# Slot 0 of the expert rows built on TensorE by one-hot selection from the on-chip conditioned rows, with the surrounding schedule rearranged

A Trainium2 kernel in raw Bass, reviewed for correctness before it was run.

## The reference

~~~python
import numpy as np
import jax
import jax.numpy as jnp
def _softmax(x, axis=-1):
    return jax.nn.softmax(x, axis=axis)
def _gelu(x):
    return jax.nn.gelu(x, approximate=True)
def _silu(x):
    return jax.nn.silu(x)
def _sigmoid(x):
    return jax.nn.sigmoid(x)
def _layernorm(x, axis=-1, eps=1e-05):
    m = jnp.mean(x, axis=axis, keepdims=True)
    v = jnp.var(x, axis=axis, keepdims=True)
    return (x - m) / jnp.sqrt(v + eps)
def _scatter_add(tgt, idx, src, axis=0):
    return tgt.at[idx].add(src)
def _segment_sum(src, seg, n):
    return jax.ops.segment_sum(src, seg, n)
kernel_name = 'mk_adaln_ffn_d1_seqx_r8_f2ea4c'
def setup_inputs(seed: int=0):
    np.random.seed(seed)
    _w = jnp.asarray
    def _rec_inputs():
        import jax
        import jax.numpy as jnp
        _rk = jax.random.key(seed)
        x = -7.109e-05 + 0.9999 * jax.random.normal(jax.random.fold_in(_rk, 1), (32, 32, 256), jnp.float32)
        _lenS = 32 - jax.random.randint(jax.random.fold_in(_rk, 7), (32,), 0, max(1, 32 // 4) + 1, jnp.int32)
        _lenS2 = 32 - jax.random.randint(jax.random.fold_in(_rk, 8), (32,), 0, max(1, 32 // 4) + 1, jnp.int32)
        itok_B_0_6 = jax.random.randint(jax.random.fold_in(_rk, 11), (32,), 0, 7, jnp.int32)
        return (x, itok_B_0_6)
    x, itok_B_0_6 = _rec_inputs()
    def _L0_cond_setup():
        import jax, jax.numpy as jnp
        import numpy as np
        B, T, D_IN, D_OUT = (16, 256, 256, 256)
        N_ADAPTERS, RANK = (8, 16)
        key = jax.random.key(seed)
        k_x, k_w, k_a, k_b, k_s, k_idx = jax.random.split(key, 6)
        x = jax.random.normal(k_x, (B, T, D_IN), dtype=jnp.float32)
        W = jax.random.normal(k_w, (D_OUT, D_IN), dtype=jnp.float32) * (1.0 / np.sqrt(D_IN))
        A = jax.random.normal(k_a, (N_ADAPTERS, RANK, D_IN), dtype=jnp.float32) * 0.02
        Bm = jax.random.normal(k_b, (N_ADAPTERS, D_OUT, RANK), dtype=jnp.float32) * 0.02
        scalings = jnp.ones((N_ADAPTERS,), dtype=jnp.float32)
        adapter_idx = jax.random.randint(k_idx, (B,), 0, N_ADAPTERS, dtype=jnp.int32)
        return {'x': x, 'W': W, 'A': A, 'Bm': Bm, 'scalings': scalings, 'adapter_idx': adapter_idx}
    _L0_cond_all = _L0_cond_setup()
    _L0_cond_in = {k: v for k, v in _L0_cond_all.items() if k in ('W', 'A', 'Bm', 'scalings')}
    del _L0_cond_all
    def _L0_ffn_setup():
        import jax, jax.numpy as jnp
        import numpy as np
        _Q_IN = 128
        _LUT_MIN = -128
        _Q_OUT = 1 << 16
        _TOP_K = 2
        _EXP_LUT = (jnp.exp(jnp.arange(_LUT_MIN, 1, dtype=jnp.float32) / _Q_IN) * _Q_OUT).astype(jnp.int32)
        def softmax_integer(logits):
            li = jnp.round(logits.astype(jnp.float32) * _Q_IN).astype(jnp.int32)
            shifted = jnp.clip(li - li.max(axis=-1, keepdims=True), _LUT_MIN, None)
            exp_vals = _EXP_LUT[shifted - _LUT_MIN]
            exp_sum = jnp.clip(exp_vals.sum(axis=-1, keepdims=True), 1, None)
            return exp_vals.astype(jnp.float32) / exp_sum.astype(jnp.float32)
        key = jax.random.key(seed)
        k0, k1, k2, k3, k4 = jax.random.split(key, 5)
        B, S, H, I, E = (4, 256, 256, 704, 8)
        x = jax.random.normal(k0, (B, S, H), dtype=jnp.float32)
        w_gate = jax.random.normal(k1, (E, H), dtype=jnp.float32) * 0.02
        w1 = jax.random.normal(k2, (E, I, H), dtype=jnp.float32) * 0.02
        w2 = jax.random.normal(k3, (E, H, I), dtype=jnp.float32) * 0.02
        w3 = jax.random.normal(k4, (E, I, H), dtype=jnp.float32) * 0.02
        return {'x': x, 'w_gate': w_gate, 'w1': w1, 'w2': w2, 'w3': w3}
    _L0_ffn_all = _L0_ffn_setup()
    _L0_ffn_in = {k: v for k, v in _L0_ffn_all.items() if k in ('w_gate', 'w1', 'w2', 'w3')}
    del _L0_ffn_all
    return {'x': x, 'itok_B_0_6': itok_B_0_6, 'L0_cond_W': _L0_cond_in['W'], 'L0_cond_A': _L0_cond_in['A'], 'L0_cond_Bm': _L0_cond_in['Bm'], 'L0_cond_scalings': _L0_cond_in['scalings'], 'L0_ffn_w_gate': _L0_ffn_in['w_gate'], 'L0_ffn_w1': _L0_ffn_in['w1'], 'L0_ffn_w2': _L0_ffn_in['w2'], 'L0_ffn_w3': _L0_ffn_in['w3']}
def reference(x, itok_B_0_6, L0_cond_W, L0_cond_A, L0_cond_Bm, L0_cond_scalings, L0_ffn_w_gate, L0_ffn_w1, L0_ffn_w2, L0_ffn_w3):
    import jax
    import jax.numpy as jnp
    def _L0_cond_ref(x, W, A, Bm, scalings, adapter_idx):
        import jax, jax.numpy as jnp
        import numpy as np
        B, T, D_IN, D_OUT = (16, 256, 256, 256)
        N_ADAPTERS, RANK = (8, 16)
        H = jnp.einsum('btd,od->bto', x, W)
        A_b = A[adapter_idx]
        B_b = Bm[adapter_idx]
        s_b = scalings[adapter_idx]
        xa = jnp.einsum('btd,brd->btr', x, A_b)
        delta = jnp.einsum('btr,bor->bto', xa, B_b)
        delta = jax.lax.stop_gradient(delta * s_b[:, None, None])
        return H + delta
    def _L0_ffn_ref(x, w_gate, w1, w2, w3):
        import jax, jax.numpy as jnp
        import numpy as np
        _Q_IN = 128
        _LUT_MIN = -128
        _Q_OUT = 1 << 16
        _TOP_K = 2
        _EXP_LUT = (jnp.exp(jnp.arange(_LUT_MIN, 1, dtype=jnp.float32) / _Q_IN) * _Q_OUT).astype(jnp.int32)
        def softmax_integer(logits):
            li = jnp.round(logits.astype(jnp.float32) * _Q_IN).astype(jnp.int32)
            shifted = jnp.clip(li - li.max(axis=-1, keepdims=True), _LUT_MIN, None)
            exp_vals = _EXP_LUT[shifted - _LUT_MIN]
            exp_sum = jnp.clip(exp_vals.sum(axis=-1, keepdims=True), 1, None)
            return exp_vals.astype(jnp.float32) / exp_sum.astype(jnp.float32)
        orig_shape = x.shape
        H = orig_shape[-1]
        xf = x.reshape(-1, H)
        T = xf.shape[0]
        E = w_gate.shape[0]
        router_logits = xf @ w_gate.T
        routing_weights = softmax_integer(router_logits)
        top_w, top_i = jax.lax.top_k(routing_weights, _TOP_K)
        top_w = top_w / top_w.sum(axis=-1, keepdims=True)
        combine = jnp.zeros((T, E), xf.dtype).at[jnp.arange(T)[:, None], top_i].add(top_w)
        out = jnp.zeros_like(xf)
        for e in range(E):
            h = jax.nn.silu(xf @ w1[e].T) * (xf @ w3[e].T)
            out = out + combine[:, e:e + 1] * (h @ w2[e].T)
        return out.reshape(orig_shape)
    x = x + _L0_ffn_ref(_L0_cond_ref(x, L0_cond_W, L0_cond_A, L0_cond_Bm, L0_cond_scalings, itok_B_0_6), L0_ffn_w_gate, L0_ffn_w1, L0_ffn_w2, L0_ffn_w3)
    return x
_drawn_inputs = setup_inputs
def setup_inputs(seed=0):
    import zlib
    import numpy as np
    out = dict(_drawn_inputs(seed))
    spreads = {'L0_cond_scalings': (1.0, 0.6)}
    factors = {'L0_cond_A': 8.0, 'L0_cond_Bm': 8.0}
    for name, (base, spread) in spreads.items():
        noise = np.random.default_rng([zlib.crc32(name.encode()), seed]).standard_normal(out[name].shape)
        drawn = base * np.exp(spread * noise) if base else spread * noise
        out[name] = jnp.asarray(drawn.astype(out[name].dtype))
    for name, factor in factors.items():
        out[name] = (out[name] * factor).astype(out[name].dtype)
    return out
~~~

## The kernel before

This version passed the check below.

Parts that the change does not touch are left out, as marked.

~~~python
from contextlib import ExitStack
import concourse.bass as bass
from concourse import mybir
P = 128
TOKENS = 1024
DIM = 256
KC = DIM // P
HALF = 512
HALVES = TOKENS // HALF
BATCH, SEQ = 32, 32
ADAPTERS, RANK = 8, 16
EXPERTS = 8
HIDDEN = 704
FULL = HIDDEN // P
TAIL = HIDDEN - FULL * P
TILES = TOKENS // P
PAIRS = EXPERTS // 2
TOP = 2
ITEM_COLS = 2 * KC * P
TAILS_AT = FULL * ITEM_COLS
DOWN_AT = TAILS_AT + KC * 2 * TAIL
W_COLS = DOWN_AT + FULL * DIM
STACK_AT = W_COLS
HI_COLS = W_COLS + DIM
SLOT_COLS = HI_COLS + W_COLS
RING = 4
RING_SHIFT = 2
PIECES = [slice(0, 2 * ITEM_COLS), slice(2 * ITEM_COLS, DOWN_AT), slice(DOWN_AT, W_COLS)]
HI_PIECES = [PIECES[0], PIECES[1], slice(DOWN_AT, HI_COLS)]
RAW_LOADS = [16, 16, 48]
PK_A = 0
PK_W = PK_A + KC * P
PK_B = PK_W + KC * DIM
PK_G = PK_B + DIM
PK_S = PK_G + KC * EXPERTS
PK_COLS = PK_S + 1
SLOTS = (TOP * TOKENS + EXPERTS * (P - 1)) // P
STEPS = 3
ITEMS = SLOTS * STEPS
WIDTH = [4 * P, 4 * P, 3 * P]
UNITS = [2 * P, 2 * P, P + TAIL]
CHOICES = TOP * TILES
SELECTED = 1
GU_BANKS = 4
HBUFS = 3
WARM_UP = 11
DIRECT = 3
SENT = SLOTS - DIRECT
KEEP_WARM = 16
PER_WORD = 6
WORDS = (SLOTS + 1) // PER_WORD
BITS = 4
GATHERED = [(0, 4), (4, 6), (6, 10), (10, 14), (14, 18), (18, 21), (21, SLOTS), (SLOTS, SLOTS)]
SCATTERED = {4: (0, 2), 5: (2, 4), 6: (4, 5), 7: (5, 7)}
PACE = 42
SHARES_AT = ITEMS - 15
SHARES_BEHIND = 15
STAGED = 1
STAGED_LOW = 3
Q_IN = 128.0
LUT_MIN = -128.0
EXP_POLY = [1.2659316303564871e-11, 9.735014572243017e-09, 6.169693278934574e-06,
            0.0031588352285325527, 1.2130615711212158, 310.5437927246094, 39749.59375]
KEY_OFFSET = 8.0 * (1 - LUT_MIN / 2)
ROUND_SIGNED = 1.5 * 2.0 ** 23
ROUND_POSITIVE = 2.0 ** 23
ALU = mybir.AluOpType
ACT = mybir.ActivationFunctionType
# ... lines 69 to 74 left out
AX_X = mybir.AxisListType.X
def moe_kernel(nc, x_dram, pack_dram, idx_dram, w_dram, wtail_dram, comb_dram, out_dram):
    c_dram = nc.dram_tensor("cond_rows", (TOKENS, DIM), F32, kind="Internal").ap()
    y_dram = nc.dram_tensor("expert_rows", (TOP * TOKENS + SLOTS * P, DIM), F32, kind="Internal").ap()
    share_dram = nc.dram_tensor("shares", (P * TOP * TILES, 1), F32, kind="Internal").ap()
    with ExitStack() as ctx:
        def sb(name, shape, dt=F32):
            return ctx.enter_context(nc.sbuf_tensor(name, shape, dt))
        def ps(name):
            return ctx.enter_context(nc.psum_tensor(name, [P, HALF], F32))
        def sem(name):
            return ctx.enter_context(nc.semaphore(name))
        zeros = sb("zeros", [P, P], F32R)
        ident = sb("ident", [P, P])
        before = sb("before", [P, P], F16)
        ones = sb("ones", [P, P], F16)
        iota_r = sb("iota_r", [P, P, CHOICES], U16)
        iota_s = sb("iota_s", [P, SLOTS + 1, CHOICES], U16)
        token_id = sb("token_id", [P, CHOICES], F16)
        spare_row = sb("spare_row", [P, SLOTS + 1])
        slot_no = sb("slot_no", [1, SLOTS + 1, EXPERTS])
        tie = sb("tie", [P, TILES * EXPERTS])
        lower = sb("lower", [P, EXPERTS, EXPERTS])
        rt = sb("rt", [P, 5, TILES * EXPERTS])
        rs = sb("rs", [P, 4, TILES])
        picked = sb("picked", [P, TILES + 1, EXPERTS], F16)
        mask = sb("mask", [P, TOP, TILES * EXPERTS])
        masked = sb("masked", [P, TOP, TILES * EXPERTS])
        filled = sb("filled", [P, EXPERTS])
        based = sb("based", [P, EXPERTS, EXPERTS])
        base_of = sb("base_of", [P, EXPERTS])
        ends = sb("ends", [P, EXPERTS])
        ends_i = sb("ends_i", [P, EXPERTS], I32)
        at_slot = sb("at_slot", [1, SLOTS + 1, EXPERTS])
        slot_f = sb("slot_f", [1, SLOTS + 1])
        slot_w = sb("slot_w", [1, SLOTS + 1])
        words_f = sb("words_f", [1, WORDS])
        words = sb("words", [1, WORDS], I32)
        digits = sb("digits", [1, SLOTS + 1])
        pos = sb("pos", [P, CHOICES], U16)
        row_of = sb("row_of", [P, CHOICES], U16)
# ... lines 116 to 143 left out
        with ExitStack() as early:
            def sb_early(name, shape, dt=F32):
                return early.enter_context(nc.sbuf_tensor(name, shape, dt))
# ... lines 147 to 156 left out
            b_t = sb_early("b_t", [P, KC, P])
            c_rows = sb_early("c_rows", [P, TILES, DIM])
            g_both = sb_early("g_both", [P, KC + 1, P], F32R)
            logits = sb_early("logits", [P, TOKENS])
        with ExitStack() as under:
            at_low = ((STAGED_LOW + RING_SHIFT) % RING) * SLOT_COLS + HI_COLS
            under.enter_context(nc.sbuf_tensor("under_raw_low", [P, at_low], F32))
            raw_low = under.enter_context(nc.sbuf_tensor("raw_low", [P, W_COLS], F32))
        w_all = sb("w_all", [P, RING * SLOT_COLS], F32R)
        y_back = rows[:, 0:TOP * TILES, :].rearrange("p (k t) d -> p k t d", k=TOP)
        x_back = raw[:, 0:KC * TOKENS].rearrange("p (c t) -> p c t", c=KC)
        out_sb = raw[:, KC * TOKENS:2 * KC * TOKENS].rearrange("p (c t) -> p c t", c=KC)
        here = ((EXPERTS // 2 + RING_SHIFT) % RING) * SLOT_COLS
        hot_out = w_all[:, here:here + DIRECT * TOKENS].rearrange("p (l t) -> p l t", l=DIRECT)
        here += DIRECT * TOKENS
        y_hi = w_all[:, here:here + DIRECT * DIM].rearrange("p (l d) -> p l d", l=DIRECT)
        here += DIRECT * DIM
        y_lo = w_all[:, here:here + DIRECT * DIM].rearrange("p (l d) -> p l d", l=DIRECT)
        tokens = iota_r[:, 0:TOKENS // CHOICES, :].rearrange("p a b -> p (a b)")
        gu = [ps(f"gu{i}") for i in range(GU_BANKS)]
        ht = [ps(f"ht{i}") for i in range(2)]
        ya = ps("ya")
        xt = ps("xt")
        x_in = [sem(f"x_in{i}") for i in range(3)]
        pack_a_in = sem("pack_a_in")
# ... lines 182 to 201 left out
        logits_out = sem("logits_out")
        logits_done = sem("logits_done")
        c_done = sem("c_done")
        c_out = sem("c_out")
        c_stored = sem("c_stored")
        dve_step = sem("dve_step")
        picked_ready = sem("picked_ready")
        ranks_done = sem("ranks_done")
        hot_ready = sem("hot_ready")
        src_done = sem("src_done")
        src_ready = sem("src_ready")
        dst_done = sem("dst_done")
        dst_ready = sem("dst_ready")
        slots_ready = sem("slots_ready")
        rows_in = [sem(f"rows_in{s}") for s in range(SLOTS)]
        whi_ready = sem("whi_ready")
        stage_in = [sem(f"stage_in{k}") for k in range(len(PIECES))]
        raw_low_in = [sem(f"raw_low_in{k}") for k in range(len(PIECES))]
        raw_free = [sem(f"raw_free{k}") for k in range(len(PIECES) - 1)]
        w_ready = sem("w_ready")
        whi_step = sem("whi_step")
        ring_free = sem("ring_free")
        xt_done = sem("xt_done")
        xs_hi_ready = sem("xs_hi_ready")
        xs_lo_ready = sem("xs_lo_ready")
# ... lines 227 to 270 left out
            return 0 if e in (STAGED, STAGED_LOW) else e - (e > STAGED) - (e > STAGED_LOW)
        LOW_HALF = slice(0, TAIL)
        def step_of(i):
            return i // STEPS, i % STEPS
        c_bank = [gu[t // 2][:, (t % 2) * DIM:(t % 2 + 1) * DIM] for t in range(TILES)]
        g_at = ya[:, 256:256 + (KC + 1) * EXPERTS]
        logits_at = [ya[:, :], xt[:, :]]
        turned_logits = ht[0][:, 0:2 * TILES * EXPERTS]
        rank_cols = TILES * EXPERTS
        src_at, occ_at, second_at = 128, 256, 256 + SLOTS + 1
        block = ctx.enter_context(nc.Block())
        @block.sync
        def _(sp):
            for kc in range(KC):
                sp.dma_start(x[:, kc, 0:HALF], x_dram[:, kc, 0:HALF]).then_inc(x_in[kc], 16)
            sp.dma_start(x[:, :, HALF:], x_dram[:, :, HALF:]).then_inc(x_in[2], 16)
            def raw_weights(e):
                landed = landed_of(e)
                for k, cols in enumerate(PIECES):
                    if turn_of(e) and k < 2:
                        sp.wait_ge(raw_free[k], turn_of(e))
                    elif turn_of(e):
                        sp.wait_ge(w_ready, in_raw_before(e) + 1)
                    sp.dma_start(from_raw(e)[:, cols], w_dram[e, :, cols]).then_inc(landed[k], 16)
                for half in range(2):
                    sp.dma_start(raw_tail(e, slice(half * TAIL, (half + 1) * TAIL)),
                                 wtail_dram[e // 2, (e % 2) * TAIL:(e % 2 + 1) * TAIL, :]).then_inc(landed[2], 16)
            raw_weights(0)
            raw_weights(1)
            sp.wait_ge(rows_in[1], 16)
            raw_weights(2)
            raw_weights(STAGED_LOW)
            sp.dma_start(y_dram[0:TOP * TOKENS, :].rearrange("(p r) (h d) -> p (r h) d", p=P, h=KC),
                         as_f32(zeros[:, :]).unsqueeze(1).broadcast_to(
                             [P, TOP * TILES * KC, P])).then_inc(rows_zeroed, 16)
            for e in range(4, EXPERTS):
                raw_weights(e)
            sp.wait_ge(w_ready, EXPERTS)
            sp.dma_start(x_back, x_dram[:, :, :]).then_inc(x_back_in, 16)
            sp.wait_ge(scattered, 16 * SENT)
            back = y_dram[0:TOP * TOKENS, :].rearrange("(k t p) d -> k p t d", k=TOP, p=P)
            for b in range(TILES // 2):
                for k in range(TOP):
                    sp.dma_start(y_back[:, k, 2 * b:2 * b + 2, :],
                                 back[k, :, 2 * b:2 * b + 2, :]).then_inc(y_in[b], 16)
            for b in range(KC * HALVES):
                sp.wait_ge(out_ready, b + 1)
                h, c = b // KC, b % KC
                sp.dma_start(out_dram[:, c, tok_of(h)], out_sb[:, c, tok_of(h)]).then_inc(out_stored, 16)
            sp.wait_ge(out_stored, 16 * KC * HALVES)
        @block.gpsimd
        def _(pool):
            nc.gpsimd.memset(as_f32(zeros[:, :]), 0.0).then_inc(zeros_ready, 1)
            nc.gpsimd.memset(as_f32(g_both[:, :, :]), 0.0).then_inc(zeros_ready, 1)
            nc.gpsimd.memset(ident[:, :], 0.0).then_inc(pool_step, 1)
            nc.gpsimd.memset(before[:, :], 1.0).then_inc(pool_step, 1)
            nc.gpsimd.memset(lower[:, :, :], float(P)).then_inc(pool_step, 1)
            nc.gpsimd.iota(adapter_i[:, :], [[0, 1]], base=0, channel_multiplier=1)
            pool.wait_ge(pool_step, 3)
            nc.gpsimd.affine_select(out=ident[:, :], in_=ident[:, :], compare_op=ALU.not_equal, fill=1.0, base=0,
                                    pattern=[[-1, P]], channel_multiplier=1).then_inc(consts_ready, 1)
            nc.gpsimd.affine_select(out=before[:, :], in_=before[:, :], compare_op=ALU.is_gt, fill=0.0, base=0,
                                    pattern=[[1, P]], channel_multiplier=-1)
            nc.gpsimd.affine_select(out=lower[:, :, :], in_=lower[:, :, :], compare_op=ALU.is_gt, fill=0.0, base=0,
                                    pattern=[[1, EXPERTS], [-1, EXPERTS]], channel_multiplier=0)
            nc.gpsimd.memset(ones[:, :], 1.0)
            for e in range(EXPERTS):
                nc.gpsimd.memset(tie[:, :].rearrange("p (t e) -> p t e", e=EXPERTS)[:, :, e:e + 1],
                                 KEY_OFFSET + EXPERTS - 1 - e)
            nc.gpsimd.iota(iota_r[:, :, :], [[1, P], [0, CHOICES]], base=0, channel_multiplier=0,
                           allow_small_or_imprecise_dtypes=True)
            nc.gpsimd.iota(iota_s[:, :, :], [[1, SLOTS + 1], [0, CHOICES]], base=0, channel_multiplier=0,
                           allow_small_or_imprecise_dtypes=True)
            nc.gpsimd.iota(token_id[:, :], [[0, TOP], [P, TILES]], base=0, channel_multiplier=1,
                           allow_small_or_imprecise_dtypes=True)
            nc.gpsimd.iota(spare_row[:, :], [[P, SLOTS + 1]], base=TOP * TOKENS, channel_multiplier=1,
                           allow_small_or_imprecise_dtypes=True)
            for i in range(PER_WORD):
                nc.gpsimd.memset(digits[:, :].rearrange("p (w i) -> p w i", i=PER_WORD)[:, :, i:i + 1],
                                 float(1 << (BITS * i)))
            nc.gpsimd.iota(slot_no[:, :, :], [[1, SLOTS + 1], [0, EXPERTS]], base=0, channel_multiplier=0,
                           allow_small_or_imprecise_dtypes=True).then_inc(consts_ready, 1)
            def gather(s):
                nc.gpsimd.indirect_dma_start(
                    out=rows[:, s, :], out_offset=None, in_=c_dram[:, :],
                    in_offset=bass.IndirectOffsetOnAxis(ap=src_i[:, s:s + 1], axis=0)).then_inc(rows_in[s], 16)
            def low(e, k):
                cols = PIECES[k]
                return nc.gpsimd.tensor_tensor(lo_part(e, cols), from_raw(e)[:, cols], as_f32(hi_part(e, cols)),
                                               ALU.subtract)
            def gathered_beside(e, k):
# ... lines 362 to 395 left out
            for e in range(RING, EXPERTS):
# ... lines 397 to 401 left out
                def high(k):
                    pool.wait_ge(raw_in[k], RAW_LOADS[k] * (turn_of(e) + 1))
                    nc.gpsimd.tensor_copy(hi_part(e, HI_PIECES[k]), raw[:, HI_PIECES[k]]).then_inc(whi_step, 1)
                high(0)
                for k in range(len(PIECES)):
# ... lines 407 to 416 left out
            nc.gpsimd.iota(tokens, [[1, TOKENS]], base=0, channel_multiplier=0,
                           allow_small_or_imprecise_dtypes=True).then_inc(pool_step, 1)
            for s in range(SCATTERED[EXPERTS - 1][1], SENT):
                pool.wait_ge(hid_done, s + PACE)
# ... lines 421 to 430 left out
            for l in range(DIRECT):
                nc.gpsimd.tensor_scalar(hot_out[:, l, :], tokens, place[:, l:l + 1], None,
                                        ALU.is_equal).then_inc(places_ready, 1)
        @block.scalar
        def _(act):
# ... lines 436 to 448 left out
            def c_copy(b):
                act.wait_ge(c_done, b + 1)
                copy(c_rows[:, 2 * b:2 * b + 2, :].rearrange("p t d -> p (t d)"), gu[b][:, :]).then_inc(c_out, 1)
                act.wait_ge(c_out, b + 1)
                act.dma_start(c_dram.rearrange("(t p) d -> p t d", p=P)[:, 2 * b:2 * b + 2, :],
                              c_rows[:, 2 * b:2 * b + 2, :]).then_inc(c_stored, 16)
            act.wait_ge(pack_a_in, 16)
            copy(pk_hi[:, 0:PK_W], pack[:, 0:PK_W]).then_inc(pk_hi_ready, 1)
# ... lines 457 to 461 left out
            act.wait_ge(turned, 1)
            copy(w_t[:, :, :, :].rearrange("p a b c -> p (a b c)"), xt[:, :]).then_inc(turned_out, 1)
            act.wait_ge(turned, 2)
            copy(b_t[:, :, :].rearrange("p a b -> p (a b)"), gu[3][:, 0:DIM]).then_inc(turned_out, 1)
            act.wait_ge(xa_masked, 1)
            copy(xa_hi[0][:, :], xa[0][:, :]).then_inc(xa_hi_ready, 1)
# ... lines 468 to 475 left out
            for h in range(HALVES):
                act.wait_ge(logits_made, h + 1)
                copy(logits[:, tok_of(h)], logits_at[h]).then_inc(logits_out, 1)
            expert_hi(0, 1)
            c_copy(0)
# ... lines 481 to 499 left out
            def slot_hi(s):
                act.wait_ge(xt_done, s + 1)
                copy(xs_hi[s % 2][:, :], xt[:, 0:DIM]).then_inc(xs_hi_ready, 1)
            def hidden_hi(i):
                act.wait_ge(ht_done, i + 1)
# ... lines 505 to 537 left out
        def _(dve):
            steps = [0]
            def chain(ins):
                steps[0] += 1
                ins.then_inc(dve_step, 1)
                dve.wait_ge(dve_step, steps[0])
            def beside(ins):
                steps[0] += 1
                ins.then_inc(dve_step, 1)
# ... lines 547 to 555 left out
            def mask_part(h):
                dve.wait_ge(xa_done, h + 1)
                nc.vector.tensor_tensor(
                    xa[h][:, :].rearrange("p (b s) -> p b s", s=SEQ),
                    ht[h][:, :].rearrange("p (b s) -> p b s", s=SEQ),
                    adapter_mask[:, h * nb:(h + 1) * nb].unsqueeze(2).broadcast_to([P, nb, SEQ]),
                    ALU.mult).then_inc(xa_masked, 1)
            def xa_lo_part(h):
                dve.wait_ge(xa_hi_ready, h + 1)
# ... lines 565 to 591 left out
            first_lo(1).then_inc(raw_free[0], 1)
            def full(i):
                return rt[:, i, :]
            def by_tile(ap):
                return ap.rearrange("p (t e) -> p t e", e=EXPERTS)
            def spread(i):
# ... lines 598 to 617 left out
            chain(nc.vector.tensor_tensor(by_tile(mask[:, 1, :]), by_tile(full(key)), spread(key_2), ALU.is_equal))
            chain(nc.vector.tensor_scalar(full(poly), full(z), EXP_POLY[0], None, ALU.mult))
            for c in EXP_POLY[1:-1]:
                chain(nc.vector.scalar_tensor_tensor(full(poly), full(poly), c, full(z), ALU.add, ALU.mult))
            chain(nc.vector.tensor_scalar(full(poly), full(poly), EXP_POLY[-1], -0.5, ALU.add, ALU.add))
            chain(nc.vector.tensor_scalar(full(poly), full(poly), ROUND_POSITIVE, ROUND_POSITIVE,
                                          ALU.add, ALU.subtract))
            chain(nc.vector.tensor_reduce(rs[:, total, :], by_tile(full(poly)), AX_X, ALU.add))
            dve.wait_ge(ranks_done, 1)
            chain(nc.vector.tensor_scalar(filled[:, :], xt[:, rank_cols:rank_cols + EXPERTS], 1.0 / P,
                                          (P - 1.0) / (2 * P), ALU.mult, ALU.add))
            chain(nc.vector.tensor_scalar(filled[:, :], filled[:, :], ROUND_POSITIVE, ROUND_POSITIVE,
                                          ALU.add, ALU.subtract))
            chain(nc.vector.scalar_tensor_tensor(
                based[:, :, :], filled[:, :].unsqueeze(1).broadcast_to([P, EXPERTS, EXPERTS]), 1.0,
                lower[:, :, :], ALU.max, ALU.mult))
            chain(nc.vector.tensor_reduce(base_of[:, :], based[:, :, :], AX_X, ALU.add))
            chain(nc.vector.tensor_tensor(by_tile(full(other)), by_tile(xt[:, 0:rank_cols]),
                                          base_of[:, :].unsqueeze(1).broadcast_to([P, TILES, EXPERTS]), ALU.add))
            chain(nc.vector.tensor_tensor(masked[:, :, :], mask[:, :, :],
                                          full(other).unsqueeze(1).broadcast_to([P, TOP, TILES * EXPERTS]), ALU.mult))
            with nc.allow_low_precision(reason="positions are whole numbers below 2944"):
                chain(nc.vector.tensor_reduce(pos[:, :],
                                              masked[:, :, :].rearrange("p k (t e) -> p (k t) e", e=EXPERTS),
                                              AX_X, ALU.add))
            beside(nc.vector.tensor_scalar(slot_of[:, :], pos[:, :], 7, None, ALU.logical_shift_right))
            chain(nc.vector.tensor_scalar(row_of[:, :], pos[:, :], P - 1, None, ALU.bitwise_and))
            beside(nc.vector.tensor_tensor(hot_s[:, :, :], iota_s[:, :, :],
                                           slot_of[:, :].unsqueeze(1).broadcast_to([P, SLOTS + 1, CHOICES]),
                                           ALU.is_equal))
            chain(nc.vector.tensor_tensor(hot_r[:, :, :], iota_r[:, :, :],
                                          row_of[:, :].unsqueeze(1).broadcast_to([P, P, CHOICES]), ALU.is_equal))
            nc.vector.tensor_tensor(tok_s[:, :, :], hot_s[:, :, :],
                                    token_id[:, :].unsqueeze(1).broadcast_to([P, SLOTS + 1, CHOICES]),
                                    ALU.mult).then_inc(hot_ready, 1)
            beside(nc.vector.scalar_tensor_tensor(ends[:, :], filled[:, :], 1.0, filled[:, :], ALU.max, ALU.max))
            dve.wait_ge(dve_step, steps[0])
            chain(nc.vector.scalar_tensor_tensor(ends[:, :], base_of[:, :], 1.0 / P, ends[:, :], ALU.mult, ALU.add))
            beside(nc.vector.tensor_copy(ends_i[:, :], ends[:, :]))
            chain(nc.vector.tensor_tensor(at_slot[:, :, :],
                                          ends[0:1, :].unsqueeze(1).broadcast_to([1, SLOTS + 1, EXPERTS]),
                                          slot_no[:, :, :], ALU.is_le))
            chain(nc.vector.tensor_reduce(slot_f[:, :], at_slot[:, :, :], AX_X, ALU.add))
            dve.wait_ge(src_done, 1)
            nc.vector.tensor_copy(src_i[:, :], xt[:, src_at:src_at + SLOTS + 1]).then_inc(src_ready, 1)
            chain(nc.vector.tensor_scalar(slot_f[:, :], slot_f[:, :], 1.0, float(EXPERTS), ALU.add, ALU.min))
            chain(nc.vector.tensor_tensor(slot_w[:, :], slot_f[:, :], digits[:, :], ALU.mult))
            chain(nc.vector.tensor_reduce(words_f[:, :], slot_w[:, :].rearrange("p (w i) -> p w i", i=PER_WORD),
                                          AX_X, ALU.add))
            nc.vector.tensor_copy(words[:, :], words_f[:, :]).then_inc(slots_ready, 1)
            def destinations():
# ... lines 669 to 681 left out
                nc.vector.scalar_tensor_tensor(share_at[:, 2, :], ya[:, second_at + SENT:second_at + SLOTS],
                                               float(TILES), share_at[:, 1, :],
                                               ALU.mult, ALU.add).then_inc(share_at_ready, 1)
            def expert_lo(k):
                cols = PIECES[k]
                dve.wait_ge(whi_ready, k + 1)
                return nc.vector.tensor_tensor(lo_part(0, cols), raw[:, cols], as_f32(hi_part(0, cols)), ALU.subtract)
            def expert_tail_lo():
                stack = stack_part(0, LOW_HALF)
                return nc.vector.tensor_tensor(stack, raw_tail(0, LOW_HALF), as_f32(stack), ALU.subtract)
            def slot_lo(s):
                dve.wait_ge(xs_hi_ready, s + 1)
                nc.vector.tensor_tensor(xs_lo[s % 2][:, :], xt[:, 0:DIM],
                                        as_f32(xs_hi[s % 2][:, :]), ALU.subtract).then_inc(xs_lo_ready, 1)
            def hidden(i):
# ... lines 697 to 699 left out
                if j < 2:
                    nc.vector.tensor_tensor(hid[i % HBUFS][:, :].rearrange("p (a b) -> p a b", b=P),
                                            bank[:, :].rearrange("p (a k b) -> p a k b", k=2, b=P)[:, :, 1, :],
                                            sg[i % 2][:, :].rearrange("p (a b) -> p a b", b=P),
                                            ALU.mult).then_inc(hid_done, 1)
                else:
                    nc.vector.tensor_tensor(hid[i % HBUFS][:, 0:P], bank[:, P:2 * P], sg[i % 2][:, 0:P], ALU.mult)
                    nc.vector.tensor_tensor(
                        hid[i % HBUFS][:, P:2 * P].rearrange("p (a b) -> p a b", b=TAIL),
                        bank[:, 2 * P + TAIL:3 * P].unsqueeze(1).broadcast_to([P, 2, TAIL]),
                        sg[i % 2][:, P:P + TAIL].unsqueeze(1).broadcast_to([P, 2, TAIL]),
                        ALU.mult).then_inc(hid_done, 1)
            def hidden_lo(i):
                dve.wait_ge(h_hi_ready, i + 1)
                nc.vector.tensor_tensor(h_lo[i % HBUFS][:, :], ht[i % 2][:, 0:2 * P], as_f32(h_hi[i % HBUFS][:, :]),
                                        ALU.subtract).then_inc(h_lo_ready, 1)
            def slot_out(s):
# ... lines 717 to 719 left out
                else:
                    dve.wait_ge(y_hi_ready, s - SENT + 1)
                    nc.vector.scalar_tensor_tensor(y_lo[:, s - SENT, :], ya[:, 0:DIM],
                                                   share[:, s - SENT:s - SENT + 1], as_f32(y_hi[:, s - SENT, :]),
                                                   ALU.mult, ALU.subtract).then_inc(y_out, 1)
            def mix(b):
                for t in (2 * b, 2 * b + 1):
                    dve.wait_ge(y1_scaled, t + 1)
                    nc.vector.scalar_tensor_tensor(y_back[:, 1, t, :], y_back[:, 1, t, :],
                                                   weight[:, TILES + t:TILES + t + 1], y_back[:, 0, t, :],
                                                   ALU.mult, ALU.add).then_inc(mixed, 1)
            def weights_of_choices(part):
                by_choice = weight[:, :].rearrange("p (k t) -> p k t", t=TILES)
                if part == 0:
                    chain(nc.vector.tensor_scalar(rs[:, total, :], rs[:, total, :], 1.0, None, ALU.max))
                    beside(nc.vector.reciprocal(rs[:, most, :], rs[:, total, :]))
                    chain(nc.vector.tensor_tensor(masked[:, :, :], mask[:, :, :],
                                                  full(poly).unsqueeze(1).broadcast_to([P, TOP, TILES * EXPERTS]),
                                                  ALU.mult))
                if part == 1:
                    chain(nc.vector.tensor_reduce(weight[:, :],
                                                  masked[:, :, :].rearrange("p k (t e) -> p (k t) e", e=EXPERTS),
                                                  AX_X, ALU.add))
                    chain(nc.vector.tensor_tensor(by_choice, by_choice,
                                                  rs[:, most, :].unsqueeze(1).broadcast_to([P, TOP, TILES]),
                                                  ALU.mult))
                if part == 2:
                    chain(nc.vector.tensor_tensor(weight_sum[:, :], weight[:, 0:TILES], weight[:, TILES:], ALU.add))
                    chain(nc.vector.reciprocal(rs[:, total, :], weight_sum[:, :]))
                if part == 3:
                    nc.vector.tensor_tensor(by_choice, by_choice,
                                            rs[:, total, :].unsqueeze(1).broadcast_to([P, TOP, TILES]),
                                            ALU.mult).then_inc(weight_ready, 1)
            expert_lo(1).then_inc(raw_free[1], 1)
            destinations()
            expert_lo(2)
            expert_tail_lo().then_inc(w_ready, 1)
            slot_lo(0)
            for i in range(ITEMS + 2):
                s, j = step_of(i)
                if i < ITEMS:
                    hidden(i)
                if j == 1 and s + 1 < SLOTS:
                    slot_lo(s + 1)
                if 1 <= i <= ITEMS:
                    hidden_lo(i - 1)
                if i >= 4 and j == 1:
# ... lines 767 to 774 left out
            for b in range(KC * HALVES):
                h, c = b // KC, b % KC
                dve.wait_ge(joined, b + 1)
                nc.vector.tensor_tensor(out_sb[:, c, tok_of(h)], gu[b][:, :], x_back[:, c, tok_of(h)],
                                        ALU.add).then_inc(out_ready, 1)
        @block.tensor
        def _(pe):
# ... lines 782 to 819 left out
            def router_of_x():
# ... lines 821 to 827 left out
                last.then_inc(g_done, 1)
            def base(t):
                tok = slice(t * P, (t + 1) * P)
                for kc in range(KC):
                    w_h, w_l = small(PK_W, DIM, DIM, kc)
                    for n, (v, w) in enumerate(((x_hi, w_h), (x_hi, w_l), (x_lo, w_h))):
                        nc.tensor.matmul(c_bank[t], v[:, kc, tok], w, start=t % 2 == 0 and kc == n == 0, stop=False,
                                         skip_group_check=True)
            def low_rank(t):
                h, at = t // (TILES // HALVES), t % (TILES // HALVES)
                tok = slice(at * P, (at + 1) * P)
# ... lines 839 to 871 left out
            turn_logits(1).then_inc(logits_done, 1)
            def conditioned(b):
                for t in (2 * b, 2 * b + 1):
                    base(t)
                for t in (2 * b, 2 * b + 1):
                    last = low_rank(t)
                last.then_inc(c_done, 1)
            pe.wait_ge(pk_lo_ready, 2)
            conditioned(0)
            conditioned(1)
            pe.wait_ge(consts_ready, 2)
            pe.wait_ge(picked_ready, 1)
            nc.tensor.matmul(xt[:, 0:rank_cols], before[:, :], picked[:, 0:TILES, :].rearrange("p t e -> p (t e)"),
                             start=True, stop=False, skip_group_check=True)
            for d in range(1, TILES + 1):
                cols = (TILES + 1 - d) * EXPERTS
                last = nc.tensor.matmul(xt[:, d * EXPERTS:(TILES + 1) * EXPERTS], ones[:, :],
                                        picked[:, 0:TILES + 1 - d, :].rearrange("p t e -> p (t e)")[:, 0:cols],
                                        start=False, stop=d == TILES, skip_group_check=True)
            last.then_inc(ranks_done, 1)
            conditioned(2)
            conditioned(3)
            pe.wait_ge(hot_ready, 1)
            for j in range(CHOICES):
                last = nc.tensor.matmul(xt[:, src_at:src_at + SLOTS + 1], hot_r[:, :, j], tok_s[:, :, j],
                                        start=j == 0, stop=j == CHOICES - 1)
            last.then_inc(src_done, 1)
            for j in range(CHOICES):
                nc.tensor.matmul(ya[:, occ_at:occ_at + SLOTS + 1], hot_r[:, :, j], hot_s[:, :, j],
                                 start=j == 0, stop=j == CHOICES - 1, skip_group_check=True)
            for j in range(TILES, CHOICES):
                last = nc.tensor.matmul(ya[:, second_at:second_at + SLOTS + 1], hot_r[:, :, j], hot_s[:, :, j],
                                        start=False, stop=j == CHOICES - 1, skip_group_check=True)
            last.then_inc(dst_done, 1)
            pe.wait_ge(c_out, TILES // 2)
            for _ in range(KEEP_WARM):
                nc.tensor.matmul(gu[GU_BANKS - 1][:, :], zeros[:, :], wide_zeros, start=True, stop=True)
            def turn_slot(s):
                pe.wait_ge(rows_in[s], 16)
                for kc in range(KC):
                    last = nc.tensor.transpose(xt[:, kc * P:(kc + 1) * P], rows[:, s, kc * P:(kc + 1) * P], ident[:, :])
                last.then_inc(xt_done, 1)
            def moving(at, offset, count):
                cols = w_all[:, bass.ds(at + offset, count * 2 * P)]
                return cols.rearrange("p (a b) -> p a b", b=2 * P)[:, :, 0:P]
            def gate_up(i, at):
                s, j = step_of(i)
                if j == 0:
                    pe.wait_ge(xs_hi_ready, s + 1)
                if i < GU_BANKS:
                    pe.wait_ge(c_out, i + 1)
                out = gu[i % GU_BANKS][:, 0:WIDTH[j]]
                n = WIDTH[j] // P
                first = j * 2 * ITEM_COLS
# ... lines 926 to 974 left out
            def join(b, l, first=False, last=False):
                h, c = b // KC, b % KC
                for part in (y_lo, y_hi):
                    ins = nc.tensor.matmul(gu[b][:, :], part[:, l, c * P:(c + 1) * P], hot_out[:, l, tok_of(h)],
                                           start=first and part is y_lo, stop=last and part is y_hi,
                                           skip_group_check=True)
                return ins
            def turn_sent(t):
                pe.wait_ge(mixed, t + 1)
                for c in range(KC):
                    b = t // (TILES // HALVES) * KC + c
                    at = t % (TILES // HALVES) * P
                    nc.tensor.matmul(gu[b][:, at:at + P], y_back[:, 1, t, c * P:(c + 1) * P], ident[:, :],
                                     is_transpose=True, start=False, stop=False, skip_group_check=True)
            word = load_words()
            at_of = {0: (1, ring_at(0))}
            turn_slot(0)
            for i in range(ITEMS + 2):
                s, j = step_of(i)
                if i < ITEMS:
                    if i < 2:
                        pe.wait_ge(raw_free[i], 1)
                    gate_up(i, at_of[s][1])
                if j == 1 and s + 1 < SLOTS:
                    turn_slot(s + 1)
                if i == ITEMS:
                    pe.wait_ge(places_ready, DIRECT)
                    pe.wait_ge(y_out, SENT + 1)
                    for b in range(1, KC * HALVES):
                        join(b, 0, first=True)
                if 1 <= i <= ITEMS:
                    turn_hidden(i - 1)
# ... lines 1007 to 1020 left out
            for b in range(KC * HALVES):
                join(b, DIRECT - 1, last=True).then_inc(joined, 1)
def kernel(**inputs):
    import numpy as np
# ... lines 1025 to 1054 left out
    args = [nc.dram_tensor(k, v.shape, mybir.dt.from_np(v.dtype), kind="ExternalInput").ap()
            for k, v in arrays.items()]
    comb_dram = nc.dram_tensor("combine_t", (EXPERTS, TOKENS), F32, kind="Internal").ap()
    out = nc.dram_tensor("out_t", (P, KC, TOKENS), F32, kind="ExternalOutput").ap()
# ... lines 1059 to 1062 left out
~~~

## The change

The first expert slot used to wait for the conditioned rows to reach DRAM and return through an indirect gather, and TensorE ran dummy matmuls meanwhile. Slot 0 always belongs to expert 0, so its transposed rows can be formed directly. A one-hot `picks` tensor is built from expert 0's positions, and `c_rows` is multiplied by it into `xt`. The gather then starts at slot 1, the keep-warm matmuls go, part of `conditioned(1)` moves behind the rank matmuls, and `slot_lo(0)` moves ahead of `destinations()`.

~~~diff
--- before.py
+++ after.py
@@ -45,13 +45,12 @@
 HBUFS = 3
 WARM_UP = 11
 DIRECT = 3
 SENT = SLOTS - DIRECT
-KEEP_WARM = 16
 PER_WORD = 6
 WORDS = (SLOTS + 1) // PER_WORD
 BITS = 4
-GATHERED = [(0, 4), (4, 6), (6, 10), (10, 14), (14, 18), (18, 21), (21, SLOTS), (SLOTS, SLOTS)]
+GATHERED = [(1, 4), (4, 6), (6, 10), (10, 14), (14, 18), (18, 21), (21, SLOTS), (SLOTS, SLOTS)]
 SCATTERED = {4: (0, 2), 5: (2, 4), 6: (4, 5), 7: (5, 7)}
 PACE = 42
 SHARES_AT = ITEMS - 15
 SHARES_BEHIND = 15
@@ -94,16 +93,18 @@
         spare_row = sb("spare_row", [P, SLOTS + 1])
         slot_no = sb("slot_no", [1, SLOTS + 1, EXPERTS])
         tie = sb("tie", [P, TILES * EXPERTS])
         lower = sb("lower", [P, EXPERTS, EXPERTS])
+        row_no = sb("row_no", [P, P])
         rt = sb("rt", [P, 5, TILES * EXPERTS])
         rs = sb("rs", [P, 4, TILES])
         picked = sb("picked", [P, TILES + 1, EXPERTS], F16)
         mask = sb("mask", [P, TOP, TILES * EXPERTS])
         masked = sb("masked", [P, TOP, TILES * EXPERTS])
         filled = sb("filled", [P, EXPERTS])
         based = sb("based", [P, EXPERTS, EXPERTS])
         base_of = sb("base_of", [P, EXPERTS])
+        first_pos = sb("first_pos", [P, TILES])
         ends = sb("ends", [P, EXPERTS])
         ends_i = sb("ends_i", [P, EXPERTS], I32)
         at_slot = sb("at_slot", [1, SLOTS + 1, EXPERTS])
         slot_f = sb("slot_f", [1, SLOTS + 1])
@@ -163,8 +164,9 @@
             under.enter_context(nc.sbuf_tensor("under_raw_low", [P, at_low], F32))
             raw_low = under.enter_context(nc.sbuf_tensor("raw_low", [P, W_COLS], F32))
         w_all = sb("w_all", [P, RING * SLOT_COLS], F32R)
         y_back = rows[:, 0:TOP * TILES, :].rearrange("p (k t) d -> p k t d", k=TOP)
+        picks = logits[:, :].rearrange("p (t r) -> p t r", r=P)
         x_back = raw[:, 0:KC * TOKENS].rearrange("p (c t) -> p c t", c=KC)
         out_sb = raw[:, KC * TOKENS:2 * KC * TOKENS].rearrange("p (c t) -> p c t", c=KC)
         here = ((EXPERTS // 2 + RING_SHIFT) % RING) * SLOT_COLS
         hot_out = w_all[:, here:here + DIRECT * TOKENS].rearrange("p (l t) -> p l t", l=DIRECT)
@@ -207,8 +209,9 @@
         dve_step = sem("dve_step")
         picked_ready = sem("picked_ready")
         ranks_done = sem("ranks_done")
         hot_ready = sem("hot_ready")
+        picks_ready = sem("picks_ready")
         src_done = sem("src_done")
         src_ready = sem("src_ready")
         dst_done = sem("dst_done")
         dst_ready = sem("dst_ready")
@@ -276,9 +279,9 @@
         g_at = ya[:, 256:256 + (KC + 1) * EXPERTS]
         logits_at = [ya[:, :], xt[:, :]]
         turned_logits = ht[0][:, 0:2 * TILES * EXPERTS]
         rank_cols = TILES * EXPERTS
-        src_at, occ_at, second_at = 128, 256, 256 + SLOTS + 1
+        src_at, occ_at, second_at = 256, 256, 256 + SLOTS + 1
         block = ctx.enter_context(nc.Block())
         @block.sync
         def _(sp):
             for kc in range(KC):
@@ -296,8 +299,9 @@
                     sp.dma_start(raw_tail(e, slice(half * TAIL, (half + 1) * TAIL)),
                                  wtail_dram[e // 2, (e % 2) * TAIL:(e % 2 + 1) * TAIL, :]).then_inc(landed[2], 16)
             raw_weights(0)
             raw_weights(1)
+            sp.wait_ge(xt_done, 1)
             sp.wait_ge(rows_in[1], 16)
             raw_weights(2)
             raw_weights(STAGED_LOW)
             sp.dma_start(y_dram[0:TOP * TOKENS, :].rearrange("(p r) (h d) -> p (r h) d", p=P, h=KC),
@@ -339,8 +343,10 @@
                                  KEY_OFFSET + EXPERTS - 1 - e)
             nc.gpsimd.iota(iota_r[:, :, :], [[1, P], [0, CHOICES]], base=0, channel_multiplier=0,
                            allow_small_or_imprecise_dtypes=True)
             nc.gpsimd.iota(iota_s[:, :, :], [[1, SLOTS + 1], [0, CHOICES]], base=0, channel_multiplier=0,
+                           allow_small_or_imprecise_dtypes=True)
+            nc.gpsimd.iota(row_no[:, :], [[1, P]], base=1, channel_multiplier=0,
                            allow_small_or_imprecise_dtypes=True)
             nc.gpsimd.iota(token_id[:, :], [[0, TOP], [P, TILES]], base=0, channel_multiplier=1,
                            allow_small_or_imprecise_dtypes=True)
             nc.gpsimd.iota(spare_row[:, :], [[P, SLOTS + 1]], base=TOP * TOKENS, channel_multiplier=1,
@@ -633,8 +639,10 @@
                 lower[:, :, :], ALU.max, ALU.mult))
             chain(nc.vector.tensor_reduce(base_of[:, :], based[:, :, :], AX_X, ALU.add))
             chain(nc.vector.tensor_tensor(by_tile(full(other)), by_tile(xt[:, 0:rank_cols]),
                                           base_of[:, :].unsqueeze(1).broadcast_to([P, TILES, EXPERTS]), ALU.add))
+            beside(nc.vector.scalar_tensor_tensor(first_pos[:, :], by_tile(full(other))[:, :, 0], 1.0,
+                                                  picked[:, 0:TILES, 0], ALU.add, ALU.mult))
             chain(nc.vector.tensor_tensor(masked[:, :, :], mask[:, :, :],
                                           full(other).unsqueeze(1).broadcast_to([P, TOP, TILES * EXPERTS]), ALU.mult))
             with nc.allow_low_precision(reason="positions are whole numbers below 2944"):
                 chain(nc.vector.tensor_reduce(pos[:, :],
@@ -649,8 +657,11 @@
                                           row_of[:, :].unsqueeze(1).broadcast_to([P, P, CHOICES]), ALU.is_equal))
             nc.vector.tensor_tensor(tok_s[:, :, :], hot_s[:, :, :],
                                     token_id[:, :].unsqueeze(1).broadcast_to([P, SLOTS + 1, CHOICES]),
                                     ALU.mult).then_inc(hot_ready, 1)
+            nc.vector.tensor_tensor(picks, row_no[:, :].unsqueeze(1).broadcast_to([P, TILES, P]),
+                                    first_pos[:, :].unsqueeze(2).broadcast_to([P, TILES, P]),
+                                    ALU.is_equal).then_inc(picks_ready, 1)
             beside(nc.vector.scalar_tensor_tensor(ends[:, :], filled[:, :], 1.0, filled[:, :], ALU.max, ALU.max))
             dve.wait_ge(dve_step, steps[0])
             chain(nc.vector.scalar_tensor_tensor(ends[:, :], base_of[:, :], 1.0 / P, ends[:, :], ALU.mult, ALU.add))
             beside(nc.vector.tensor_copy(ends_i[:, :], ends[:, :]))
@@ -750,12 +761,12 @@
                     nc.vector.tensor_tensor(by_choice, by_choice,
                                             rs[:, total, :].unsqueeze(1).broadcast_to([P, TOP, TILES]),
                                             ALU.mult).then_inc(weight_ready, 1)
             expert_lo(1).then_inc(raw_free[1], 1)
+            slot_lo(0)
             destinations()
             expert_lo(2)
             expert_tail_lo().then_inc(w_ready, 1)
-            slot_lo(0)
             for i in range(ITEMS + 2):
                 s, j = step_of(i)
                 if i < ITEMS:
                     hidden(i)
@@ -877,9 +888,9 @@
                     last = low_rank(t)
                 last.then_inc(c_done, 1)
             pe.wait_ge(pk_lo_ready, 2)
             conditioned(0)
-            conditioned(1)
+            base(2)
             pe.wait_ge(consts_ready, 2)
             pe.wait_ge(picked_ready, 1)
             nc.tensor.matmul(xt[:, 0:rank_cols], before[:, :], picked[:, 0:TILES, :].rearrange("p t e -> p (t e)"),
                              start=True, stop=False, skip_group_check=True)
@@ -888,25 +899,32 @@
                 last = nc.tensor.matmul(xt[:, d * EXPERTS:(TILES + 1) * EXPERTS], ones[:, :],
                                         picked[:, 0:TILES + 1 - d, :].rearrange("p t e -> p (t e)")[:, 0:cols],
                                         start=False, stop=d == TILES, skip_group_check=True)
             last.then_inc(ranks_done, 1)
+            base(3)
+            low_rank(2)
+            low_rank(3).then_inc(c_done, 1)
             conditioned(2)
             conditioned(3)
             pe.wait_ge(hot_ready, 1)
             for j in range(CHOICES):
                 last = nc.tensor.matmul(xt[:, src_at:src_at + SLOTS + 1], hot_r[:, :, j], tok_s[:, :, j],
                                         start=j == 0, stop=j == CHOICES - 1)
             last.then_inc(src_done, 1)
+            pe.wait_ge(picks_ready, 1)
+            for kc in range(KC):
+                for t in range(TILES):
+                    pe.wait_ge(c_out, t // 2 + 1)
+                    last = nc.tensor.matmul(xt[:, kc * P:(kc + 1) * P], c_rows[:, t, kc * P:(kc + 1) * P],
+                                            picks[:, t, :], start=t == 0, stop=t == TILES - 1)
+            last.then_inc(xt_done, 1)
             for j in range(CHOICES):
                 nc.tensor.matmul(ya[:, occ_at:occ_at + SLOTS + 1], hot_r[:, :, j], hot_s[:, :, j],
                                  start=j == 0, stop=j == CHOICES - 1, skip_group_check=True)
             for j in range(TILES, CHOICES):
                 last = nc.tensor.matmul(ya[:, second_at:second_at + SLOTS + 1], hot_r[:, :, j], hot_s[:, :, j],
                                         start=False, stop=j == CHOICES - 1, skip_group_check=True)
             last.then_inc(dst_done, 1)
-            pe.wait_ge(c_out, TILES // 2)
-            for _ in range(KEEP_WARM):
-                nc.tensor.matmul(gu[GU_BANKS - 1][:, :], zeros[:, :], wide_zeros, start=True, stop=True)
             def turn_slot(s):
                 pe.wait_ge(rows_in[s], 16)
                 for kc in range(KC):
                     last = nc.tensor.transpose(xt[:, kc * P:(kc + 1) * P], rows[:, s, kc * P:(kc + 1) * P], ident[:, :])
@@ -987,9 +1005,8 @@
                     nc.tensor.matmul(gu[b][:, at:at + P], y_back[:, 1, t, c * P:(c + 1) * P], ident[:, :],
                                      is_transpose=True, start=False, stop=False, skip_group_check=True)
             word = load_words()
             at_of = {0: (1, ring_at(0))}
-            turn_slot(0)
             for i in range(ITEMS + 2):
                 s, j = step_of(i)
                 if i < ITEMS:
                     if i < 2:
~~~

## The check

The check is the build for the chip, then a run in the instruction-level simulator with its race detector on. The run must end, and the outputs must be finite and agree with the reference within bounds. The ways it can end:

A. it passes
B. a data race: two accesses to the same memory (SBUF, PSUM or DRAM) that nothing orders, a PSUM bank conflict among them
C. a semaphore race: a wait that different increments can meet, or an increment or clear that is not ordered with a wait and can change what the wait sees
D. deadlock or hang: instructions wait on each other for ever, whether the build finds the cycle, the simulator stops, or the run times out
E. NaN or inf turns up in an output or on the way
F. wrong values: finite, but they differ from the reference by more than the check allows
G. a read of memory that was never written or still holds another tile's data, or an access out of bounds
H. the build refuses the kernel: no space, an operand or instruction that the hardware rules do not allow, or a check of the builder such as low-precision accumulation
I. the chip stops the program with an error

## The review, before the run

**PSUM bank `xt` (least trusted).** `ps()` allocates `[P, 512]` F32, which is 2 KiB per partition, so `xt` is exactly one bank. After the change it holds two things at once:
- the source indices at columns 256:280 (`src_at` moved from 128 to 256);
- the slot-0 rows at columns 0:256.

TensorE finishes the indices with `last.then_inc(src_done, 1)`. It then waits only for `picks_ready` and `c_out` before the `start=True` matmuls into `xt[:, kc * P:(kc + 1) * P]`.

VectorE signals `picks_ready` first. It then runs the two `ends` operations, `ends_i`, `at_slot` and `slot_f`. Only after those does it execute `dve.wait_ge(src_done, 1)` and `tensor_copy(src_i[:, :], xt[:, src_at:...])`. That copy signals `src_ready`, and TensorE never waits for it.

The VectorE read of 256:280 and the TensorE writes of 0:256 are therefore unordered, in one bank and on all four quadrants. `c_out` does not visibly close the gap, since ACT raises it after copying `gu`.

They also probably overlap in time. VectorE reaches the copy after five small instructions, while TensorE streams up to sixteen fp32 matmuls of N=128, the first ones needing only `c_out >= 1`. Moving `src_at` keeps the columns apart, but the Trainium skill's PSUM page says disjoint columns of one bank and quadrant still collide.

The old version was ordered here. `turn_slot(0)` waited for `rows_in[0]`, whose gather reads `src_i`. Elsewhere the shown code puts concurrent work in different banks (`occ` in `ya`, logits halves in `ya` and `xt`). `slot_hi(0)` on ACT likewise reads this bank with no order against the `src_i` copy. A `pe.wait_ge(src_ready, 1)` before the selection would close both.

**SBUF reuse.** `logits` and `c_rows` are early tensors under `w_all`.
- A slot is 8448 columns. Experts 0 and 1 sit from column 16896 up; experts 2 and 3 sit below.
- The visible early tensors plus likely hidden ones come to about 16.5k columns, so only experts 2 and 3 should overlap them.
- `raw_low` spans 12800:16896 and can cover both tensors.
- `sp.wait_ge(xt_done, 1)` precedes `raw_weights(2)` and `raw_weights(STAGED_LOW)`, so loads and the conversions waiting on them follow the TensorE reads. `rows_in[1]` still covers the stores. Safe on the visible lines.
- `picks` overwrites `logits` after the routing that consumed `logits_done`. Safe.

**Counts.** `xt_done` gets one increment from the selection in place of `turn_slot(0)`, and `turn_slot(1)` gives the second, so `slot_hi(s)` at `s + 1` still matches. `c_done` reaches 2 through `low_rank(3).then_inc`. `rows_in[0]` has no visible waiter left.

**Deadlock.** `c_done` 2 now follows `picked_ready`. ACT performs `expert_hi(0, 1)` and `c_copy(0)` earlier, so the routing should not need `c_copy(1)`. SP's new wait needs only the first two weight loads. `slot_lo(0)` needs only `xt_done` and ACT. No cycle found.

**`slot_lo(0)` before `destinations()`.** TensorE may start `gate_up` sooner. Its first write of the down projection to `ya` needs `hidden(0)` and `hidden_lo(0)`, which still follow `destinations()` on VectorE. Safe.

**Selection arithmetic.** `first_pos` is `(other + 1) * picked` for expert 0, and `row_no` runs 1..128. Unpicked tokens give 0 and match nothing; positions of 128 or more match nothing. `base_of[0]` is 0, and `ALU.max` with 1.0 gives each expert at least one slot. Unused rows become finite zeros.

**Orientation, dtype, writes.** `c_rows.T @ picks` gives [dim, row], as the transposes did, in fp32. `first_pos` goes through `beside`, and a later `chain` waits for it. `row_no` is written before `consts_ready` 2, which reaches VectorE through `ranks_done`. Both `kc` groups close before the next start, and clearing bits leaves data in place.

**Space.** `row_no` and `first_pos` add 544 bytes per partition. SBUF looks tight, and the hidden lines prevent an exact count.

Chances: A 24%, B 61%, C 2%, D 4%, E 1%, F 2%, G 2%, H 4%, I 0%.

Forecast: B.

## The result

The version failed with a data race.

~~~text
PsumBankConflict: PSUM bank conflict (core 0): DVE READ(xt) and the earlier PE WRITE(xt) both use PSUM bank 7, partitions 0-31, and nothing orders them: the earlier instruction is PE instruction #166 and engine DVE is only synchronized with PE instructions through #152. Two engines may not access one 2048-byte PSUM bank within the same 32-partition quadrant at the same time, reads included and whether or not their bytes overlap (here partitions 0-127 on PE and 0-127 on DVE): the bank is one single-ported RAM per partition and the hardware does not arbitrate. On trn2 the NEFF runs to completion and NRT reports TRAINIUM_NC_ERROR_TYPE_PSUM_COLLISION (NRT_EXEC_COMPLETED_WITH_ERR, code 1004), a colliding read can return corrupted data and a colliding Activation or DVE write is mostly dropped; measured for every pairing of a PE write, an Activation read or write and a DVE read or write in one block, clean across quadrants and across banks. Order the two with a semaphore wait, or put them on different banks. (neuron-cc's scheduler fences such pairs, in a pass concourse does not run; Tile serializes the accesses to each PSUM bank.)
Prior Instruction I-1736 :  PE Matmult wait:S[c_out]>=3 out=[dt.float32@xt_set+128:[[512, 128], [1, 128]]] in=[dt.float32@logits_set+640:[[1024, 128], [1, 128]], dt.float32@c_rows_set+1408:[[2048, 128], [1, 128]]] start_tensor_calc=False stop_tensor_calc=False tile_size=(128, 128) tile_position=(0, 0) 
Current Instruction I-1074 : DVE TensorCopy wait:S[src_done]>=1 out=[dt.uint32@src_i_set:[[24, 128], [1, 24]]] in=[dt.float32@xt_set+256:[[512, 128], [1, 24]]]  update:S[src_ready]++1
~~~

## The repair

A later version passed the same check. Against the failing version:

~~~diff
--- before.py
+++ after.py
@@ -274,19 +274,19 @@
             return 0 if e in (STAGED, STAGED_LOW) else e - (e > STAGED) - (e > STAGED_LOW)
         LOW_HALF = slice(0, TAIL)
         def step_of(i):
             return i // STEPS, i % STEPS
         c_bank = [gu[t // 2][:, (t % 2) * DIM:(t % 2 + 1) * DIM] for t in range(TILES)]
         g_at = ya[:, 256:256 + (KC + 1) * EXPERTS]
         logits_at = [ya[:, :], xt[:, :]]
         turned_logits = ht[0][:, 0:2 * TILES * EXPERTS]
         rank_cols = TILES * EXPERTS
-        src_at, occ_at, second_at = 256, 256, 256 + SLOTS + 1
+        src_at, occ_at, second_at = 0, 256, 256 + SLOTS + 1
         block = ctx.enter_context(nc.Block())
         @block.sync
         def _(sp):
             for kc in range(KC):
                 sp.dma_start(x[:, kc, 0:HALF], x_dram[:, kc, 0:HALF]).then_inc(x_in[kc], 16)
             sp.dma_start(x[:, :, HALF:], x_dram[:, :, HALF:]).then_inc(x_in[2], 16)
             def raw_weights(e):
                 landed = landed_of(e)
                 for k, cols in enumerate(PIECES):
@@ -664,19 +664,19 @@
             beside(nc.vector.scalar_tensor_tensor(ends[:, :], filled[:, :], 1.0, filled[:, :], ALU.max, ALU.max))
             dve.wait_ge(dve_step, steps[0])
             chain(nc.vector.scalar_tensor_tensor(ends[:, :], base_of[:, :], 1.0 / P, ends[:, :], ALU.mult, ALU.add))
             beside(nc.vector.tensor_copy(ends_i[:, :], ends[:, :]))
             chain(nc.vector.tensor_tensor(at_slot[:, :, :],
                                           ends[0:1, :].unsqueeze(1).broadcast_to([1, SLOTS + 1, EXPERTS]),
                                           slot_no[:, :, :], ALU.is_le))
             chain(nc.vector.tensor_reduce(slot_f[:, :], at_slot[:, :, :], AX_X, ALU.add))
             dve.wait_ge(src_done, 1)
-            nc.vector.tensor_copy(src_i[:, :], xt[:, src_at:src_at + SLOTS + 1]).then_inc(src_ready, 1)
+            nc.vector.tensor_copy(src_i[:, :], ht[1][:, src_at:src_at + SLOTS + 1]).then_inc(src_ready, 1)
             chain(nc.vector.tensor_scalar(slot_f[:, :], slot_f[:, :], 1.0, float(EXPERTS), ALU.add, ALU.min))
             chain(nc.vector.tensor_tensor(slot_w[:, :], slot_f[:, :], digits[:, :], ALU.mult))
             chain(nc.vector.tensor_reduce(words_f[:, :], slot_w[:, :].rearrange("p (w i) -> p w i", i=PER_WORD),
                                           AX_X, ALU.add))
             nc.vector.tensor_copy(words[:, :], words_f[:, :]).then_inc(slots_ready, 1)
             def destinations():
                 dve.wait_ge(dst_done, 1)
                 dve.wait_ge(src_ready, 1)
                 beside(nc.vector.scalar_tensor_tensor(dst_a[:, :], ya[:, second_at:second_at + SLOTS + 1],
@@ -901,19 +901,19 @@
                                         start=False, stop=d == TILES, skip_group_check=True)
             last.then_inc(ranks_done, 1)
             base(3)
             low_rank(2)
             low_rank(3).then_inc(c_done, 1)
             conditioned(2)
             conditioned(3)
             pe.wait_ge(hot_ready, 1)
             for j in range(CHOICES):
-                last = nc.tensor.matmul(xt[:, src_at:src_at + SLOTS + 1], hot_r[:, :, j], tok_s[:, :, j],
+                last = nc.tensor.matmul(ht[1][:, src_at:src_at + SLOTS + 1], hot_r[:, :, j], tok_s[:, :, j],
                                         start=j == 0, stop=j == CHOICES - 1)
             last.then_inc(src_done, 1)
             pe.wait_ge(picks_ready, 1)
             for kc in range(KC):
                 for t in range(TILES):
                     pe.wait_ge(c_out, t // 2 + 1)
                     last = nc.tensor.matmul(xt[:, kc * P:(kc + 1) * P], c_rows[:, t, kc * P:(kc + 1) * P],
                                             picks[:, t, :], start=t == 0, stop=t == TILES - 1)
             last.then_inc(xt_done, 1)
~~~

## Which parts matter

Each of these was run through the same check:

- only the part of the repair at lines 283 to 283 (from `src_at, occ_at, second_at = 256, 256, 256 + SLOTS + 1`) of the failing version: failed with a data race, as before
- only the part of the repair at lines 910 to 910 (from `last = nc.tensor.matmul(xt[:, src_at:src_at + SLOTS + 1], hot_r[:, :, `) of the failing version: failed with a data race, as before
- the repair without its part at lines 283 to 283 (from `src_at, occ_at, second_at = 256, 256, 256 + SLOTS + 1`) of the failing version: passed the check
- the repair without its part at lines 673 to 673 (from `nc.vector.tensor_copy(src_i[:, :], xt[:, src_at:src_at + SLOTS + 1]).t`) of the failing version: failed with a data race, as before

## Why

The fault is an unordered pair of accesses to PSUM bank 7, which is `xt`. `ps()` allocates `[P, HALF]` F32, so one tensor fills one 2 KiB bank. After the change this bank holds the source indices at columns 256:280 and the slot-0 rows at columns 0:256.

The code order on the two engines is this:

- TensorE writes the indices into `xt[:, src_at:src_at + SLOTS + 1]` and signals `last.then_inc(src_done, 1)`. It then waits for `picks_ready` and `c_out` and issues the selection matmuls into `xt[:, kc * P:(kc + 1) * P]`.
- VectorE signals `picks_ready`, then runs five more instructions (two for `ends`, then `ends_i`, `at_slot` and `slot_f`). Only then does it execute `dve.wait_ge(src_done, 1)` and the `tensor_copy` from `xt` into `src_i`.

`picks_ready` therefore comes before the read, so it cannot tell TensorE that the read is over. The copy raises `src_ready`, but no TensorE line before the selection waits for it.

The message fits by count. The prior matmul writes `xt_set+128`, so `kc` is 1. It reads `logits_set+640`, which is 5 × 128, and `c_rows_set+1408`, which is 5 × 256 + 128, so `t` is 5. Its wait `S[c_out]>=3` is `t // 2 + 1`. That is the fourteenth of sixteen selection matmuls. Counting one PE instruction per matmul, 166 − 14 = 152, the last index matmul and the one that raises `src_done`. VectorE knows TensorE only up to there.

The kernel before was ordered. Its next write to `xt` was `turn_slot(0)`, which waited for `rows_in[0]`, and that gather reads `src_i`. The change removed this path.

The repair puts the indices in another bank. The matmul writes `ht[1][:, src_at:...]` and the copy reads `ht[1]`. The selection then has `xt` free of the copy, so the two accesses no longer meet in a bank. This is a cure, not a silencing.

The runs of parts decide which lines count:

- The repair without the `src_at` line passed, so that line has nothing to do with the fault. Columns 256:280 of `ht[1]` serve as well as 0:24.
- The `src_at` line alone failed as before, since both accesses stay in `xt`.
- The matmul line alone failed, and so did the repair without the copy line. In both, VectorE still reads `xt` with nothing to order that read against the selection. The copy line is what removes the reported pair.
- The copy line without the matmul line was not run. By the code it would read columns of `ht[1]` that do not hold the indices, so the two lines belong together.

A `pe.wait_ge(src_ready, 1)` before the selection would order the pair within `xt`, at the price of a TensorE wait (not run).

The message names one pair only. By the shown lines, ACT's `slot_hi(0)` read of `xt` was also unordered with the same copy. No run reports that pair, and the repair removes it too. The shown parts of the kernel do not print the body of `turn_hidden`, which presumably writes `ht` later (`hidden_lo` reads it there); the passing run speaks for its order.

## On a chip

Yes, if the two accesses overlap in time, which no run here measured. The Trainium skill's PSUM page says that a VectorE read and a TensorE write in one bank and quadrant collide even at disjoint columns, raise PSUM_COLLISION with status 1004, and mostly give the reader wrong data. Here that data is `src_i`, the row numbers for the gathers.

## The review in hindsight

The review was right on letter and place. The step that decided it was to follow `src_ready` and find that "TensorE never waits for it", after noting that VectorE signals `picks_ready` before the copy. It also did not let the move of `src_at` to 256 pass as a separation: "Moving `src_at` keeps the columns apart, but" the bank and quadrant are what count. Finally it compared with the old code, where the wait on `rows_in[0]` supplied the order.

One step was not needed. The review argued that the two accesses "probably overlap in time" from instruction counts. The tool's message rests on missing order alone: VectorE "is only synchronized with PE instructions through #152". The missing wait would have been enough for the forecast.

Its proposed wait on `src_ready` was not run. The repair that passed took the other route and changed the bank.

## What to carry to other kernels

When a change replaces a slow path by a direct one, list what the old path ordered by the way; here the wait on a gather also kept the next PSUM write behind the read of the indices. Two values in one PSUM bank and quadrant, touched by different engines, need an order between the reader of one and the writer of the other, and moving columns inside the bank does not supply it, as the failing version itself shows: its indices at 256:280 shared no column with the rows at 0:256. A signal that the reading engine sends before its read says nothing about the end of that read. Moving a value to another bank takes the producer's line and the reader's line together, and the other users of the new bank have to be checked in the same way.
